# A change to a kernel

A Trainium2 kernel in raw Bass for eight cores. Each change is traced through the code before it is run; then its result is given, and at the end why.

## The kernel

This version passes the check below.

~~~python
from contextlib import ExitStack
import numpy as np
import concourse.bass as bass
from concourse import mybir
F32 = mybir.dt.float32
F32R = mybir.dt.float32r
I32 = mybir.dt.int32
ALU = mybir.AluOpType
ACT = mybir.ActivationFunctionType
AXIS = mybir.AxisListType
CORES = 8
P = 128
FIELDS = 32
DIM = 64
HID = 64
DIRECT = 64
OUT = HID + DIRECT
N = 512
SPT = N // DIM
HALF = FIELDS // 2
GATHERS = FIELDS * SPT // P
X_ROWS = 2 * FIELDS
GROUPS = P // FIELDS
RIGHTS = FIELDS // GROUPS
UNIT = RIGHTS // 2
LEFTS = HID // FIELDS
PLAIN = (0, 0)
SPLIT = ((0, UNIT), (1, 0), (1, UNIT))
NSPLIT = len(SPLIT)
PLAINS = UNIT // 2
MIXED = UNIT - PLAINS
FIRST = 1
OTHERS = slice(0, NSPLIT, 2)
LEFT0_STEP = 4
X_SLOTS = 3
OTHER_SLOTS = 2
STACK_SLOTS = 2
PAIR_TILES = 2
SPREAD = 2
ALONE = 2 * PAIR_TILES
SETS = ((2, 3, 4), (5, 6, 7))
SET_AT = (2, 8)
PAIR_ROWS = HALF * PAIR_TILES
STACK = 3 * PAIR_ROWS
FIRST_GATHERS = 14
EARLY_GATHERS = 21
EARLY_WRITES = 6
SET_WRITES = 10
WRITE_AHEAD = 8
LATE = (0, 2, 3, 5, 7, 9, 11)
WARM = 7
KIND_ALONE = UNIT
KIND_STACK = UNIT + 1
FIRST_KINDS = UNIT + 1
KINDS = FIRST_KINDS + PAIR_TILES
def build(nc, ids, table, spreads, w0_pairs, w0_stacks, w1_blocks, W_top1, W_top2, columns, dense, out):
    S = dense.shape[1]
    DENSE = dense.shape[0]
    TILES = S // SPT
    H1, H2 = W_top1.shape[1], W_top2.shape[1]
    M1, M2 = H1 // P, H2 // P
    LOW = DIRECT + DENSE
    assert FIELDS * 2 == HID == DIM and HALF * SPT == P and TILES % PAIR_TILES == 0
    assert M1 == 2 * LEFTS and M2 == 2 and LOW <= P and EARLY_GATHERS + LATE[-1] == GATHERS * TILES
    x_dram = nc.dram_tensor("x_rows", (TILES, X_ROWS, N), F32, kind="Internal").ap()
    with ExitStack() as ctx:
        def sb(name, shape, dt=F32):
            return ctx.enter_context(nc.sbuf_tensor(name, shape, dt))
        def ps(name, shape):
            return ctx.enter_context(nc.psum_tensor(name, shape, F32))
        def sem(name):
            return ctx.enter_context(nc.semaphore(name))
        id_base = sb("id_base", [P, GATHERS * TILES + GATHERS], I32)
        table_rows = sb("table_rows", [P, GATHERS * TILES], I32)
        rows = sb("rows", [P, TILES, GATHERS, DIM])
        xrot = sb("xrot", [P, X_SLOTS, RIGHTS, N])
        xoth = sb("xoth", [P, OTHER_SLOTS, N])
        turns = sb("turns", [P, UNIT + 2, P])
        xt = sb("xt", [FIELDS, SPREAD, N])
        xlow = sb("xlow", [P, N])
        xhigh = sb("xhigh", [P, N])
        z0 = sb("z0", [P, UNIT, N])
        za = sb("za", [PAIR_TILES * FIELDS, N])
        za_early = sb("za_early", [FIELDS, SPREAD, N])
        zq = sb("zq", [P, N])
        zqh = sb("zqh", [P, N], F32R)
        zql = sb("zql", [P, N], F32R)
        zps = sb("zps", [P, STACK_SLOTS, N], F32R)
        zp = sb("zp", [P, PLAINS, N])
        zmh = sb("zmh", [P, MIXED, N], F32R)
        zml = sb("zml", [P, MIXED, N], F32R)
        z = sb("z", [P, NSPLIT, UNIT, N])
        zh = sb("zh", [P, NSPLIT, UNIT, N], F32R)
        zl = sb("zl", [P, NSPLIT, UNIT, N], F32R)
        sum_low = sb("sum_low", [P, S])
        sum_high = sb("sum_high", [P, S])
        w0 = sb("w0", [P, KINDS, OUT])
        wp = sb("wp", [P, PAIR_TILES, OUT], F32R)
        w1p = sb("w1p", [P, UNIT, OUT])
        w1mh = sb("w1mh", [P, MIXED, OUT], F32R)
        w1ml = sb("w1ml", [P, MIXED, OUT], F32R)
        w1h = sb("w1h", [P, NSPLIT, UNIT, OUT], F32R)
        w1l = sb("w1l", [P, NSPLIT, UNIT, OUT], F32R)
        cols = sb("cols", [P, columns.shape[1]])
        hA = sb("hA", [P, M1, S])
        hB = sb("hB", [P, M2, S])
        yrow = sb("yrow", [1, S])
        flat = z[:, :, :, :].rearrange("p i j n -> p i (j n)")
        w0_ab = flat[:, 1, 0:2 * FIRST_KINDS * OUT].rearrange("p (e k o) -> p e k o", e=2, k=FIRST_KINDS)
        w1s = flat[:, 2, 0:NSPLIT * UNIT * OUT].rearrange("p (i j o) -> p i j o", i=NSPLIT, j=UNIT)
        w0_st = hA[:, :, :].rearrange("p m s -> p (m s)").rearrange("p (e k o) -> p e k o", e=2, k=PAIR_TILES)
        flat_rows = rows[:, :, :, :].rearrange("p t g d -> p (t g d)")
        wA = flat_rows[:, 0:2 * H1].rearrange("p (k n) -> p k n", k=2)
        wB = flat_rows[:, 2 * H1:2 * H1 + M1 * H2].rearrange("p (m n) -> p m n", m=M1)
        x32 = zps[:, 0:SPREAD, :].bitcast(F32)
        bias0 = cols[:, 0:1]
        bias1 = cols[:, 1:2]
        biasA = cols[:, 2:2 + M1]
        biasB = cols[:, 2 + M1:2 + M1 + M2]
        wC = cols[:, 2 + M1 + M2:2 + M1 + 2 * M2]
        y0 = ps("y0", [P, N])
        other = ps("other", [P, N])
        y1 = ps("y1", [P, 2, N])
        topA = ps("topA", [P, LEFTS + MIXED, N])
        left = topA[:, 0:LEFTS, :]
        spread = [[y1[:, 0, :], y1[:, 1, :], topA[:, LEFTS, :], topA[:, LEFTS + 1, :]],
                  [y1[:, 1, :], topA[:, 1, :], y1[:, 1, :], topA[:, 1, :]]]
        turned = [y1[0:FIELDS, 0, :], y1[0:FIELDS, 1, :]]
        zm = topA[:, LEFTS:LEFTS + MIXED, :]
        def first_layer(t):
            return y1[:, 1, :] if t == 1 else y0[:]
        ids_in = sem("ids_in")
        rows_known = sem("rows_known")
        gathered = [sem(f"gathered{t}") for t in range(TILES)]
        x_written = [sem(f"x_written{t}") for t in range(TILES)]
        w0_in = sem("w0_in")
        cols_in = sem("cols_in")
        w1_in = [sem(f"w1_in{i}") for i in range(2)]
        w1p_in = sem("w1p_in")
        top_in = sem("top_in")
        w0_stack_in = sem("w0_stack_in")
        w0_folded = sem("w0_folded")
        stack_folded = sem("stack_folded")
        wp_high = sem("wp_high")
        wp_low = sem("wp_low")
        w1_high = sem("w1_high")
        w1_low = sem("w1_low")
        spreads_in = sem("spreads_in")
        x32_in = [sem(f"x32_in{t}") for t in range(SPREAD)]
        zeros_made = sem("zeros_made")
        t_spread = sem("t_spread")
        t_copied = sem("t_copied")
        x_spread = sem("x_spread")
        x_copied = sem("x_copied")
        x_first_in = [sem(f"x_first_in{s}") for s in range(X_SLOTS)]
        x_second_in = [sem(f"x_second_in{s}") for s in range(X_SLOTS)]
        other_in = [sem(f"other_in{s}") for s in range(OTHER_SLOTS)]
        other_ready = sem("other_ready")
        alone_in = [sem(f"alone_in{t}") for t in range(ALONE)]
        alone_made = sem("alone_made")
        alone_late_made = sem("alone_late_made")
        set_in = sem("set_in")
        set_made = sem("set_made")
        set_high = sem("set_high")
        set_low = sem("set_low")
        stack_in = [sem(f"stack_in{s}") for s in range(STACK_SLOTS)]
        left_ready = [sem(f"left_ready{i}") for i in range(LEFTS)]
        z0_made = sem("z0_made")
        plain_made = sem("plain_made")
        z_made = [sem(f"z_made{i}") for i in range(NSPLIT)]
        z_high = [sem(f"z_high{i}") for i in range(NSPLIT)]
        z_low = [sem(f"z_low{i}") for i in range(NSPLIT)]
        l0_done = sem("l0_done")
        plain_done = sem("plain_done")
        mixed_made = sem("mixed_made")
        mixed_high = sem("mixed_high")
        mixed_low = sem("mixed_low")
        mixed_high_done = sem("mixed_high_done")
        mixed_low_done = sem("mixed_low_done")
        w1m_high = sem("w1m_high")
        w1m_low = sem("w1m_low")
        high_done = [sem(f"high_done{i}") for i in range(NSPLIT)]
        low_done = [sem(f"low_done{i}") for i in range(NSPLIT)]
        direct_relu = sem("direct_relu")
        direct_summed = sem("direct_summed")
        last_relu = sem("last_relu")
        last_summed = sem("last_summed")
        hA_mm = sem("hA_mm")
        hA_ready = [sem(f"hA_ready{e}") for e in range(2)]
        hB_mm = sem("hB_mm")
        hB_ready = sem("hB_ready")
        y_mm = sem("y_mm")
        y_ready = sem("y_ready")
        y_out = sem("y_out")
        X_LOADS = GROUPS * 16
        OTHER_LOADS = GROUPS * 16
        STACK_LOADS = 3 * 16
        LEFT_PARTS = (2, 4)
        LOWER, UPPER = range(GROUPS // 2), range(GROUPS // 2, GROUPS)
        LAST = TILES - 1
        block = ctx.enter_context(nc.Block())
        def at_least(eng, s, value):
            if value > 0:
                eng.wait_ge(s, value)
        def view(ap, offset, dims):
            return bass.AP(ap.tensor, ap.offset + offset, [list(ap.ap[0])] + [list(d) for d in dims])
        def x_rows(t, row, dims):
            return bass.AP(x_dram.tensor, x_dram.offset + (t * X_ROWS + row) * N, [list(d) for d in dims])
        def set_pairs_before(k):
            return sum(len(s) for s in SETS[:k])
        def first_loads(t):
            return (t // X_SLOTS + (1 if t % X_SLOTS >= SPREAD else 0)) * X_LOADS
        def second_loads(t):
            return (t // X_SLOTS + 1) * X_LOADS
        def load_x(eng, t, halves, groups=range(GROUPS)):
            s = t % X_SLOTS
            for h in halves:
                for g in groups:
                    src = x_rows(t, RIGHTS * g + UNIT * h, [[N, FIELDS], [1, UNIT * N]])
                    eng.dma_start(
                        xrot[FIELDS * g:FIELDS * (g + 1), s, UNIT * h:UNIT * (h + 1), :].rearrange("p j n -> p (j n)"),
                        src).then_inc((x_second_in if h else x_first_in)[s], 16)
        def load_x32(eng, t, g):
            mine = slice(HALF * g, HALF * (g + 1))
            eng.dma_start(x32[mine, t, :].rearrange("f (s d) -> f s d", d=DIM), rows[:, t, g, :]).then_inc(x32_in[t], 16)
        def other_loads(t):
            return t // OTHER_SLOTS * OTHER_LOADS
        def load_alone(eng, t):
            g = FIELDS * (t - SPREAD)
            for part, row in ((xlow, 0), (xhigh, HALF)):
                eng.dma_start(part[g:g + FIELDS, :],
                              x_rows(t, row, [[N, FIELDS], [1, N]])).then_inc(alone_in[t], 16)
        def write_x(eng, t, copy):
            dst = x_rows(t, copy * FIELDS, [[DIM, P], [HALF * N, GATHERS], [1, DIM]])
            eng.dma_start(dst, rows[:, t, :, :]).then_inc(x_written[t], 16)
        def load_other(eng, t, groups=range(GROUPS)):
            for g in groups:
                eng.dma_start(xoth[FIELDS * g:FIELDS * (g + 1), t % OTHER_SLOTS, :],
                              x_rows(t, LEFT0_STEP * g, [[N, FIELDS], [1, N]])).then_inc(other_in[t % OTHER_SLOTS], 16)
        @block.gpsimd
        def _(pool):
            pool.wait_ge(ids_in, 16)
            nc.gpsimd.tensor_tensor(
                table_rows[:].rearrange("p (t g) -> p t g", g=GATHERS),
                id_base[:, 0:GATHERS * TILES].rearrange("p (t g) -> p t g", g=GATHERS),
                view(id_base[:], GATHERS * TILES, [[0, TILES], [1, GATHERS]]),
                ALU.add).then_inc(rows_known, 1)
            pool.wait_ge(rows_known, 1)
            def gather(n):
                t, g = divmod(n, GATHERS)
                pool.indirect_dma_start(
                    out=rows[:, t, g, :], out_offset=None, in_=table,
                    in_offset=bass.IndirectOffsetOnAxis(ap=table_rows[:, n:n + 1], axis=0),
                ).then_inc(gathered[t], 16)
            def low1(i, t):
                pool.wait_ge(z_high[i], t + 1)
                at_least(pool, low_done[i], t)
                nc.gpsimd.tensor_tensor(zl[:, i, :, :], z[:, i, :, :], zh[:, i, :, :].bitcast(F32),
                                        ALU.subtract).then_inc(z_low[i], 1)
            def products_alone_late():
                for t in range(SPREAD, ALONE):
                    pool.wait_ge(alone_in[t], 32)
                mine = slice(0, PAIR_TILES * FIELDS)
                nc.gpsimd.tensor_tensor(za[:], xlow[mine, :], xhigh[mine, :], ALU.mult).then_inc(alone_late_made, 1)
            def products_set(k):
                pool.wait_ge(set_in, 32 * set_pairs_before(k + 1))
                if k:
                    pool.wait_ge(set_high, k)
                    pool.wait_ge(set_low, k)
                mine = slice(0, PAIR_ROWS * len(SETS[k]))
                nc.gpsimd.tensor_tensor(zq[mine, :], xlow[mine, :], xhigh[mine, :], ALU.mult).then_inc(set_made, 1)
            def low_set(k):
                pool.wait_ge(set_high, k + 1)
                if k:
                    for s in range(STACK_SLOTS):
                        used = [n for n in range(SETS[0][0], SETS[k][0]) if n % STACK_SLOTS == s]
                        pool.wait_ge(stack_in[s], len(used) * STACK_LOADS)
                mine = slice(0, PAIR_ROWS * len(SETS[k]))
                nc.gpsimd.tensor_tensor(zql[mine, :], zq[mine, :], zqh[mine, :].bitcast(F32),
                                        ALU.subtract).then_inc(set_low, 1)
            def gather_late(t):
                if t < len(LATE):
                    for n in range(LATE[t - 1], LATE[t]):
                        gather(EARLY_GATHERS + n)
            for n in range(FIRST_GATHERS):
                gather(n)
            pool.wait_ge(x_copied, UNIT * SPREAD)
            for n in range(FIRST_GATHERS, EARLY_GATHERS):
                gather(n)
            low1(FIRST, 0)
            low1(0, 0)
            products_alone_late()
            low1(2, 0)
            for t in range(1, TILES):
                low1(0, t)
                if t in SET_AT:
                    products_set(SET_AT.index(t))
                gather_late(t)
                if t < LAST:
                    low1(1, t)
                if t in SET_AT:
                    low_set(SET_AT.index(t))
                if t < LAST:
                    low1(2, t)
        @block.sync
        def _(sp):
            sp.dma_start(id_base[:], ids).then_inc(ids_in, 16)
            def load_set(k):
                for m, n in enumerate(SETS[k]):
                    g = PAIR_ROWS * m
                    both = [[N, HALF], [X_ROWS * N, PAIR_TILES], [1, N]]
                    sp.dma_start(xlow[g:g + PAIR_ROWS, :], x_rows(PAIR_TILES * n, 0, both)).then_inc(set_in, 16)
                    sp.dma_start(xhigh[g:g + PAIR_ROWS, :], x_rows(PAIR_TILES * n, HALF, both)).then_inc(set_in, 16)
            def stack_pair(n):
                k = next(k for k, s in enumerate(SETS) if n in s)
                g = PAIR_ROWS * SETS[k].index(n)
                s = n % STACK_SLOTS
                sp.wait_ge(set_high, k + 1)
                sp.wait_ge(set_low, k + 1)
                if n > SETS[0][0] + 1:
                    sp.wait_ge(l0_done, PAIR_TILES * (n - 1))
                for part, source in enumerate((zqh, zqh, zql)):
                    sp.dma_start(zps[PAIR_ROWS * part:PAIR_ROWS * (part + 1), s, :].bitcast(F32),
                                 source[g:g + PAIR_ROWS, :].bitcast(F32)).then_inc(stack_in[s], 16)
            sp.wait_ge(gathered[0], 16 * GATHERS)
            sp.wait_ge(zeros_made, 2)
            load_x32(sp, 0, 0)
            for copy in range(2):
                write_x(sp, 0, copy)
            sp.wait_ge(gathered[1], 16 * GATHERS)
            for g in range(GATHERS):
                load_x32(sp, 1, g)
            for copy in range(2):
                write_x(sp, 1, copy)
            sp.wait_ge(gathered[2], 16 * GATHERS)
            for copy in range(2):
                write_x(sp, 2, copy)
            sp.wait_ge(x_written[0], 32)
            load_x(sp, 0, [1])
            sp.wait_ge(gathered[3], 16 * GATHERS)
            for copy in range(2):
                write_x(sp, 3, copy)
            sp.wait_ge(x_written[2], 32)
            load_other(sp, 2)
            load_x(sp, 2, [0])
            load_alone(sp, 2)
            sp.wait_ge(x_written[3], 32)
            load_alone(sp, 3)
            sp.wait_ge(x_written[1], 32)
            load_x(sp, 1, [1])
            load_x(sp, 2, [1])
            for t in range(4, EARLY_WRITES):
                sp.wait_ge(gathered[t], 16 * GATHERS)
                for copy in range(2):
                    write_x(sp, t, copy)
            for t in range(TILES):
                if SET_WRITES <= t + WRITE_AHEAD < TILES:
                    sp.wait_ge(gathered[t + WRITE_AHEAD], 16 * GATHERS)
                    for copy in range(2):
                        write_x(sp, t + WRITE_AHEAD, copy)
                n = t // PAIR_TILES + 1
                if t % PAIR_TILES == 0 and ALONE <= PAIR_TILES * n < TILES:
                    stack_pair(n)
                if t + X_SLOTS < TILES:
                    u = t + X_SLOTS
                    sp.wait_ge(x_written[u], 32)
                    sp.wait_ge(other_ready, u - OTHER_SLOTS + 1)
                    load_other(sp, u)
                    if t + 1 in SET_AT:
                        k = SET_AT.index(t + 1)
                        for m in SETS[k]:
                            for v in range(PAIR_TILES * m, PAIR_TILES * (m + 1)):
                                sp.wait_ge(x_written[v], 32)
                        if k:
                            sp.wait_ge(set_made, k)
                        else:
                            sp.wait_ge(alone_late_made, 1)
                        load_set(k)
                    sp.wait_ge(plain_made, t + 1)
                    sp.wait_ge(mixed_made, t + 1)
                    sp.wait_ge(z_made[1], t + 1)
                    load_x(sp, u, [0])
                    if t == 0:
                        for w in range(EARLY_WRITES, SET_WRITES):
                            sp.wait_ge(gathered[w], 16 * GATHERS)
                            for copy in range(2):
                                write_x(sp, w, copy)
                    sp.wait_ge(z_made[0], t + 1)
                    sp.wait_ge(z_made[2], t + 1)
                    load_x(sp, u, [1])
                if t == TILES - X_SLOTS:
                    for u in range(TILES):
                        sp.wait_ge(x_written[u], 32)
                    sp.dma_start(sum_low[DIRECT:LOW, :], dense).then_inc(top_in, 16)
                    sp.dma_start(wA[0:LOW, 0, :], W_top1[0:LOW, :]).then_inc(top_in, 16)
                    sp.dma_start(wA[:, 1, :], W_top1[LOW:LOW + OUT, :]).then_inc(top_in, 16)
                    sp.dma_start(wB, W_top2.rearrange("(m p) n -> p m n", p=P)).then_inc(top_in, 16)
            sp.wait_ge(y_ready, 1)
            sp.dma_start(out.rearrange("b a -> a b"), yrow[0:1, :]).then_inc(y_out, 16)
            sp.wait_ge(y_out, 16)
        @block.scalar
        def _(act):
            def place_other(t):
                act.wait_ge(other_in[t % OTHER_SLOTS], other_loads(t))
                act.wait_ge(z0_made, UNIT * t)
                nc.scalar.activation(other[:], xoth[:, t % OTHER_SLOTS, :], ACT.Copy).then_inc(other_ready, 1)
            def hidden_out(t, i):
                act.wait_ge(l0_done, t + 1)
                if i == 0:
                    at_least(act, plain_made, t)
                    at_least(act, mixed_made, t)
                    at_least(act, z_made[0], t)
                else:
                    at_least(act, z_made[1], t)
                    at_least(act, z_made[2], t)
                pieces = ((0, 0, HID), (HID, 0, HID)) if i == 0 else tuple(
                    (FIELDS * g, FIELDS * (1 - g % 2), FIELDS) for g in range(GROUPS))
                for dst, h, n in pieces:
                    nc.scalar.activation(left[dst:dst + n, i, :], first_layer(t)[DIRECT + h:DIRECT + h + n, :], ACT.Relu,
                                         bias=bias0[DIRECT + h:DIRECT + h + n, :]).then_inc(left_ready[i], 1)
            def direct_out(t):
                act.wait_ge(l0_done, t + 1)
                nc.scalar.activation(first_layer(t)[0:DIRECT, :], first_layer(t)[0:DIRECT, :], ACT.Relu,
                                     bias=bias0[0:DIRECT, :]).then_inc(direct_relu, 1)
            def last_out(t):
                act.wait_ge(low_done[NSPLIT - 1], t + 1)
                nc.scalar.activation(y1[:, t % 2, :], y1[:, t % 2, :], ACT.Relu, bias=bias1).then_inc(last_relu, 1)
            def round1(i, t):
                act.wait_ge(z_made[i], t + 1)
                at_least(act, high_done[i], t)
                at_least(act, z_low[i], t)
                nc.scalar.activation(zh[:, i, :, :], z[:, i, :, :], ACT.Copy).then_inc(z_high[i], 1)
            def round_mixed(t):
                act.wait_ge(mixed_made, t + 1)
                at_least(act, mixed_high_done, t)
                at_least(act, mixed_low, t)
                nc.scalar.activation(zmh[:], zm, ACT.Copy).then_inc(mixed_high, 1)
            def round_set(k):
                act.wait_ge(set_made, k + 1)
                if k:
                    for s in range(STACK_SLOTS):
                        used = [n for n in range(SETS[0][0], SETS[k][0]) if n % STACK_SLOTS == s]
                        act.wait_ge(stack_in[s], len(used) * STACK_LOADS)
                rows_of = slice(0, PAIR_ROWS * len(SETS[k]))
                nc.scalar.activation(zqh[rows_of, :], zq[rows_of, :], ACT.Copy).then_inc(set_high, 1)
            def copy_spread(t, j):
                act.wait_ge(x_spread, UNIT * t + j + 1)
                nc.scalar.activation(xrot[:, t, j, :], spread[t][j], ACT.Copy).then_inc(x_copied, 1)
            def copy_turned(t):
                act.wait_ge(t_spread, t + 1)
                nc.scalar.activation(xt[:, t, :], turned[t], ACT.Copy).then_inc(t_copied, 1)
            act.dma_start(cols[:], columns).then_inc(cols_in, 16)
            act.wait_ge(zeros_made, 1)
            act.dma_start(turns[0:FIELDS, :, :], spreads).then_inc(spreads_in, 16)
            act.wait_ge(ids_in, 16)
            nc.scalar.activation(hB[:, 0, 0:1], id_base[:, 0:1].bitcast(F32), ACT.Copy)
            act.dma_start(w0_ab, w0_pairs).then_inc(w0_in, 16)
            act.wait_ge(gathered[0], 16 * GATHERS)
            act.wait_ge(zeros_made, 2)
            load_x32(act, 0, 1)
            act.dma_start(w1p[:], w1_blocks[:, 0, :, :]).then_inc(w1p_in, 16)
            act.dma_start(w1s[:, FIRST, :, :], w1_blocks[:, 1 + FIRST, :, :]).then_inc(w1_in[0], 16)
            act.dma_start(w0_st, w0_stacks).then_inc(w0_stack_in, 16)
            act.dma_start(w1s[:, OTHERS, :, :], w1_blocks[:, 1 + OTHERS.start:1 + OTHERS.stop:OTHERS.step, :, :]).then_inc(w1_in[1], 16)
            for j in range(UNIT):
                copy_spread(0, j)
            copy_turned(0)
            act.wait_ge(w1p_in, 16)
            nc.scalar.activation(w1mh[:], w1p[:, PLAINS:UNIT, :], ACT.Copy).then_inc(w1m_high, 1)
            act.wait_ge(w1_in[0], 16)
            nc.scalar.activation(w1h[:, FIRST, :, :], w1s[:, FIRST, :, :], ACT.Copy).then_inc(w1_high, 1)
            act.wait_ge(stack_folded, 1)
            nc.scalar.activation(wp[0:STACK, :, :], w0[0:STACK, KIND_STACK:KINDS, :], ACT.Copy).then_inc(wp_high, 1)
            act.wait_ge(w1_in[1], 16)
            nc.scalar.activation(w1h[:, OTHERS, :, :], w1s[:, OTHERS, :, :], ACT.Copy).then_inc(w1_high, 1)
            act.wait_ge(cols_in, 16)
            hidden_out(0, 0)
            copy_spread(1, 0)
            copy_spread(1, 1)
            direct_out(0)
            copy_spread(1, 2)
            copy_spread(1, 3)
            copy_turned(1)
            act.wait_ge(x_copied, UNIT * SPREAD)
            hidden_out(0, 1)
            round_mixed(0)
            round1(FIRST, 0)
            round1(0, 0)
            place_other(2)
            round1(2, 0)
            hidden_out(1, 0)
            direct_out(1)
            hidden_out(1, 1)
            for t in range(1, TILES):
                round1(0, t)
                round1(1, t)
                round_mixed(t)
                if t + 2 < TILES:
                    place_other(t + 2)
                round1(2, t)
                if t in SET_AT:
                    round_set(SET_AT.index(t))
                if t + 1 < TILES:
                    direct_out(t + 1)
                    hidden_out(t + 1, 0)
                    hidden_out(t + 1, 1)
                last_out(t - 1)
            last_out(LAST)
            for m in range(0, M1, 2):
                act.wait_ge(hA_mm, m + 1)
                nc.scalar.activation(hA[:, m, :], topA[:, m, 0:S], ACT.Relu,
                                     bias=biasA[:, m:m + 1]).then_inc(hA_ready[0], 1)
            for m in range(M2):
                act.wait_ge(hB_mm, m + 1)
                nc.scalar.activation(hB[:, m, :], (y0 if m else other)[:, 0:S], ACT.Relu,
                                     bias=biasB[:, m:m + 1]).then_inc(hB_ready, 1)
            act.wait_ge(y_mm, 1)
            nc.scalar.activation(yrow[0:1, :], y1[0:1, 0, 0:S], ACT.Copy).then_inc(y_ready, 1)
        @block.vector
        def _(dve):
            def low_weights(units, n):
                dve.wait_ge(w1_high, n)
                nc.vector.tensor_tensor(w1l[:, units, :, :], w1s[:, units, :, :], w1h[:, units, :, :].bitcast(F32),
                                        ALU.subtract).then_inc(w1_low, 1)
            def low_stack():
                dve.wait_ge(wp_high, 1)
                mine = slice(PAIR_ROWS, 2 * PAIR_ROWS)
                nc.vector.tensor_tensor(wp[mine, :, :], w0[mine, KIND_STACK:KINDS, :], wp[mine, :, :].bitcast(F32),
                                        ALU.subtract).then_inc(wp_low, 1)
            def products_alone(t):
                dve.wait_ge(t_copied, t + 1)
                nc.vector.tensor_tensor(za_early[:, t, :], other[0:FIELDS, :], xt[:, t, :], ALU.mult).then_inc(alone_made, 1)
            def products0_start(t):
                dve.wait_ge(other_ready, t + 1)
                at_least(dve, l0_done, t)
                for j in range(UNIT):
                    dve.wait_ge(x_copied, UNIT * t + j + 1)
                    nc.vector.tensor_tensor(z0[:, j, :], other[:], xrot[:, t, j, :], ALU.mult).then_inc(z0_made, 1)
            def products0(t):
                s = t % X_SLOTS
                dve.wait_ge(x_first_in[s], first_loads(t))
                dve.wait_ge(other_ready, t + 1)
                dve.wait_ge(l0_done, t)
                nc.vector.tensor_tensor(z0[:], view(other[:], 0, [[0, UNIT], [1, N]]), xrot[:, s, 0:UNIT, :],
                                        ALU.mult).then_inc(z0_made, UNIT)
            def operands(unit, t):
                i, first = unit
                s = t % X_SLOTS
                dve.wait_ge(left_ready[i], (t + 1) * LEFT_PARTS[i])
                if first:
                    dve.wait_ge(x_second_in[s], second_loads(t))
                elif t < SPREAD:
                    dve.wait_ge(x_copied, UNIT * (t + 1))
                else:
                    dve.wait_ge(x_first_in[s], first_loads(t))
                return view(left[:, i, :], 0, [[0, UNIT], [1, N]]), xrot[:, s, first:first + UNIT, :]
            def products_plain(t):
                hidden, x = operands(PLAIN, t)
                at_least(dve, plain_done, t)
                nc.vector.tensor_tensor(zp[:], hidden[:, 0:PLAINS, :], x[:, 0:PLAINS, :], ALU.mult).then_inc(plain_made, 1)
            def products_mixed(t):
                hidden, x = operands(PLAIN, t)
                at_least(dve, mixed_low, t)
                nc.vector.tensor_tensor(zm, hidden[:, PLAINS:UNIT, :], x[:, PLAINS:UNIT, :],
                                        ALU.mult).then_inc(mixed_made, 1)
            def low_mixed(t):
                dve.wait_ge(mixed_high, t + 1)
                at_least(dve, mixed_low_done, t)
                nc.vector.tensor_tensor(zml[:], zm, zmh[:].bitcast(F32), ALU.subtract).then_inc(mixed_low, 1)
            def products1(i, t):
                hidden, x = operands(SPLIT[i], t)
                at_least(dve, z_low[i], t)
                nc.vector.tensor_tensor(z[:, i, :, :], hidden, x, ALU.mult).then_inc(z_made[i], 1)
            def low1(i, t):
                dve.wait_ge(z_high[i], t + 1)
                at_least(dve, low_done[i], t)
                nc.vector.tensor_tensor(zl[:, i, :, :], z[:, i, :, :], zh[:, i, :, :].bitcast(F32),
                                        ALU.subtract).then_inc(z_low[i], 1)
            def sum_direct(t):
                dve.wait_ge(direct_relu, t + 1)
                nc.vector.reduce_sum(sum_low[0:DIRECT, t * SPT:(t + 1) * SPT],
                                     first_layer(t)[0:DIRECT, :].rearrange("p (a d) -> p a d", d=DIM),
                                     axis=AXIS.X).then_inc(direct_summed, 1)
            def sum_last(t):
                dve.wait_ge(last_relu, t + 1)
                nc.vector.reduce_sum(sum_high[:, t * SPT:(t + 1) * SPT],
                                     y1[:, t % 2, :].rearrange("p (a d) -> p a d", d=DIM),
                                     axis=AXIS.X).then_inc(last_summed, 1)
            nc.vector.memset(turns[:], 0.0).then_inc(zeros_made, 1)
            nc.vector.memset(x32, 0.0).then_inc(zeros_made, 1)
            nc.vector.memset(zq[:], 0.0).then_inc(zeros_made, 1)
            dve.wait_ge(w0_in, 16)
            nc.vector.tensor_tensor(w0[:, 0:FIRST_KINDS, :], w0_ab[:, 0, :, :], w0_ab[:, 1, :, :], ALU.add).then_inc(w0_folded, 1)
            dve.wait_ge(w0_folded, 1)
            nc.vector.tensor_copy(w0[0:FIELDS, 0, :], w0_ab[0:FIELDS, 0, 0, :]).then_inc(w0_folded, 1)
            products0_start(0)
            products_alone(0)
            dve.wait_ge(w1m_high, 1)
            nc.vector.tensor_tensor(w1ml[:], w1p[:, PLAINS:UNIT, :], w1mh[:].bitcast(F32), ALU.subtract).then_inc(w1m_low, 1)
            low_weights(FIRST, 1)
            dve.wait_ge(w0_stack_in, 16)
            nc.vector.tensor_tensor(w0[:, KIND_STACK:KINDS, :], w0_st[:, 0, :, :], w0_st[:, 1, :, :],
                                    ALU.add).then_inc(stack_folded, 1)
            low_stack()
            low_weights(OTHERS, 2)
            products_plain(0)
            products_mixed(0)
            products0_start(1)
            products_alone(1)
            sum_direct(0)
            products1(FIRST, 0)
            products1(0, 0)
            low_mixed(0)
            dve.wait_ge(w1_low, 2)
            products1(2, 0)
            for t in range(1, TILES):
                if t + 1 < TILES:
                    products0(t + 1)
                sum_direct(t)
                products1(0, t)
                products_plain(t)
                if t > 1:
                    sum_last(t - 2)
                products1(1, t)
                products_mixed(t)
                products1(2, t)
                low_mixed(t)
            sum_last(LAST - 1)
            low1(1, LAST)
            low1(2, LAST)
            sum_last(LAST)
            for m in range(1, M1, 2):
                dve.wait_ge(hA_mm, m + 1)
                nc.vector.tensor_scalar(hA[:, m, :], topA[:, m, 0:S], biasA[:, m:m + 1], 0.0, op0=ALU.add,
                                        op1=ALU.max).then_inc(hA_ready[1], 1)
        @block.tensor
        def _(pe):
            def layer0(t):
                y = first_layer(t)
                if t == 1:
                    pe.wait_ge(t_copied, SPREAD)
                elif t:
                    last_used = 1 if t == 2 else t
                    for i in range(LEFTS):
                        pe.wait_ge(left_ready[i], last_used * LEFT_PARTS[i])
                    pe.wait_ge(direct_summed, last_used)
                for j in range(UNIT):
                    pe.wait_ge(z0_made, UNIT * t + j + 1)
                    nc.tensor.matmul(y, w0[:, j, :], z0[:, j, :], start=(j == 0), stop=False)
                if t < SPREAD:
                    pe.wait_ge(alone_made, t + 1)
                    mm = nc.tensor.matmul(y, w0[0:HALF, KIND_ALONE, :], za_early[0:HALF, t, :], start=False, stop=True)
                elif t < ALONE:
                    pe.wait_ge(alone_late_made, 1)
                    mine = slice(FIELDS * (t - SPREAD), FIELDS * (t - SPREAD) + HALF)
                    mm = nc.tensor.matmul(y, w0[mine, KIND_ALONE, :], za[mine, :], start=False, stop=True)
                else:
                    n = t // PAIR_TILES
                    s = n % STACK_SLOTS
                    pe.wait_ge(stack_in[s], len([m for m in range(SETS[0][0], n + 1) if m % STACK_SLOTS == s]) * STACK_LOADS)
                    mm = nc.tensor.matmul(y, wp[0:STACK, t % PAIR_TILES, :], zps[0:STACK, s, :], start=False, stop=True)
                mm.then_inc(l0_done, 1)
            def layer1_plain(t):
                at_least(pe, last_summed, t - 1)
                if t == 1:
                    for i in range(LEFTS):
                        pe.wait_ge(left_ready[i], (t + 1) * LEFT_PARTS[i])
                    pe.wait_ge(direct_summed, t + 1)
                pe.wait_ge(plain_made, t + 1)
                for j in range(PLAINS):
                    mm = nc.tensor.matmul(y1[:, t % 2, :], w1p[:, j, :], zp[:, j, :], start=(j == 0), stop=False)
                mm.then_inc(plain_done, 1)
            def mixed_highs(t):
                pe.wait_ge(mixed_high, t + 1)
                for j in range(MIXED):
                    for w in (w1mh, w1ml):
                        mm = nc.tensor.matmul(y1[:, t % 2, :], w[:, j, :], zmh[:, j, :], start=False, stop=False)
                mm.then_inc(mixed_high_done, 1)
            def mixed_lows(t):
                pe.wait_ge(mixed_low, t + 1)
                for j in range(MIXED):
                    mm = nc.tensor.matmul(y1[:, t % 2, :], w1mh[:, j, :], zml[:, j, :], start=False, stop=False)
                mm.then_inc(mixed_low_done, 1)
            def layer1_high(i, t):
                pe.wait_ge(z_high[i], t + 1)
                for j in range(UNIT):
                    for w in (w1h, w1l):
                        mm = nc.tensor.matmul(y1[:, t % 2, :], w[:, i, j, :], zh[:, i, j, :], start=False, stop=False)
                mm.then_inc(high_done[i], 1)
            def layer1_low(i, t):
                pe.wait_ge(z_low[i], t + 1)
                for j in range(UNIT):
                    mm = nc.tensor.matmul(y1[:, t % 2, :], w1h[:, i, j, :], zl[:, i, j, :], start=False,
                                          stop=(i == NSPLIT - 1 and j == UNIT - 1))
                mm.then_inc(low_done[i], 1)
            def spread_x(t):
                pe.wait_ge(x32_in[t], GATHERS * 16)
                if t:
                    pe.wait_ge(z0_made, UNIT * t)
                    pe.wait_ge(alone_made, t)
                nc.tensor.matmul(other[:], turns[:, 0, :], x32[:, t, :], start=True, stop=True).then_inc(other_ready, 1)
                for j in range(UNIT):
                    if t:
                        pe.wait_ge(x_copied, (2, 4, 5, 6)[j])
                    nc.tensor.matmul(spread[t][j], turns[:, 1 + j, :], x32[:, t, :], start=True, stop=True).then_inc(x_spread, 1)
                pe.wait_ge(x_copied, (1, 7)[t])
                nc.tensor.matmul(turned[t], turns[:, 1 + UNIT, 0:FIELDS], x32[:, t, :], start=True, stop=True).then_inc(t_spread, 1)
            pe.wait_ge(zeros_made, 3)
            pe.wait_ge(ids_in, 16)
            for _ in range(WARM):
                nc.tensor.matmul(y1[:, 1, :], zq[:, 0:OUT], zq[:], start=True, stop=True)
            pe.wait_ge(spreads_in, 16)
            spread_x(0)
            pe.wait_ge(w0_folded, 2)
            layer0(0)
            spread_x(1)
            pe.wait_ge(w1p_in, 16)
            layer1_plain(0)
            layer0(1)
            pe.wait_ge(w1m_low, 1)
            mixed_highs(0)
            pe.wait_ge(w1_low, 1)
            layer1_high(FIRST, 0)
            pe.wait_ge(w1_low, 2)
            layer1_high(0, 0)
            mixed_lows(0)
            layer1_low(FIRST, 0)
            layer1_high(2, 0)
            for t in range(1, TILES):
                if t + 1 == ALONE:
                    pe.wait_ge(wp_low, 1)
                if t + 1 < TILES:
                    layer0(t + 1)
                if t == 1:
                    layer1_low(0, 0)
                layer1_plain(t)
                layer1_low(2, t - 1)
                layer1_high(0, t)
                layer1_high(1, t)
                layer1_low(0, t)
                mixed_highs(t)
                layer1_high(2, t)
                mixed_lows(t)
                if t == LAST:
                    pe.wait_ge(top_in, 4 * 16)
                    pe.wait_ge(direct_summed, TILES)
                    pe.wait_ge(plain_made, TILES)
                    pe.wait_ge(mixed_low, TILES)
                    for i in range(NSPLIT):
                        pe.wait_ge(z_made[i], TILES)
                    for m in range(M1):
                        nc.tensor.matmul(topA[:, m, 0:S], wA[0:LOW, 0, m * P:(m + 1) * P], sum_low[0:LOW, :],
                                         start=True, stop=False)
                layer1_low(1, t)
            layer1_low(2, LAST)
            pe.wait_ge(last_summed, TILES)
            for m in range(M1):
                nc.tensor.matmul(topA[:, m, 0:S], wA[:, 1, m * P:(m + 1) * P], sum_high[:], start=False,
                                 stop=True).then_inc(hA_mm, 1)
            for a in range(M1):
                pe.wait_ge(hA_ready[a % 2], a // 2 + 1)
                for m in range(M2):
                    mm = nc.tensor.matmul((y0 if m else other)[:, 0:S], wB[:, a, m * P:(m + 1) * P], hA[:, a, :],
                                          start=(a == 0), stop=(a == M1 - 1))
                    if a == M1 - 1:
                        mm.then_inc(hB_mm, 1)
            for m in range(M2):
                pe.wait_ge(hB_ready, m + 1)
                mm = nc.tensor.matmul(y1[0:1, 0, 0:S], wC[:, m:m + 1], hB[:, m, :],
                                      start=(m == 0), stop=(m == M2 - 1))
            mm.then_inc(y_mm, 1)
def pair_fields():
    g, q = (a.reshape(P, 1) for a in np.unravel_index(np.arange(P), (GROUPS, FIELDS)))
    j = np.arange(UNIT).reshape(1, UNIT)
    left = np.broadcast_to((LEFT0_STEP * g + q) % FIELDS, (P, UNIT))
    right = (RIGHTS * g + j + q) % FIELDS
    r, tile = (a.reshape(P, 1) for a in np.unravel_index(np.arange(P) % PAIR_ROWS, (HALF, PAIR_TILES)))
    mine = (tile == np.arange(PAIR_TILES).reshape(1, PAIR_TILES)) & (np.arange(P).reshape(P, 1) < STACK)
    alone = q < HALF
    left = np.concatenate([left, np.where(alone, q, FIELDS), np.where(mine, r, FIELDS)], axis=1)
    right = np.concatenate([right, np.where(alone, q + HALF, FIELDS), np.where(mine, r + HALF, FIELDS)], axis=1)
    return left, right
def kernel(**inputs):
    import concourse.bacc as bacc
    from concourse.bass_utils import run_bass_kernel_spmd
    a = {name: np.asarray(value) for name, value in inputs.items()}
    ids, dense = a["ids"], a["dense_ctx"]
    B = ids.shape[0]
    S = B // CORES
    TILES = S // SPT
    tables = [a[f"tbl_{f}"] for f in range(FIELDS)]
    table = np.concatenate(tables, axis=0)
    starts = np.cumsum([0] + [t.shape[0] for t in tables[:-1]]).astype(np.int32)
    base = np.repeat(starts.reshape(GATHERS, HALF), SPT, axis=1).T
    def direct_first(w):
        return np.concatenate([w[HID:], w[:HID]], axis=0)
    w0 = direct_first(a["L0_rec_w0"]).reshape(OUT, FIELDS, FIELDS)
    w0 = np.pad(w0, ((0, 0), (0, 1), (0, 1))).transpose(1, 2, 0)
    left, right = pair_fields()
    both = np.stack([w0[left, right], w0[right, left]], axis=1)
    w0_pairs = np.ascontiguousarray(both[:, :, :FIRST_KINDS])
    w0_stacks = np.ascontiguousarray(both[:, :, FIRST_KINDS:])
    w1 = a["L0_rec_w1"].reshape(OUT, HID, FIELDS).transpose(1, 2, 0)
    g, q = (v.reshape(P, 1) for v in np.unravel_index(np.arange(P), (GROUPS, FIELDS)))
    j = np.arange(UNIT).reshape(1, UNIT)
    units = [w1[FIELDS * ((g + i) % LEFTS) + q, (RIGHTS * g + first + j + q) % FIELDS] for i, first in (PLAIN,) + SPLIT]
    w1_blocks = np.ascontiguousarray(np.stack(units, axis=1))
    m = np.arange(P)
    turned = [(LEFT0_STEP * (m // FIELDS) + m) % FIELDS] + [(RIGHTS * (m // FIELDS) + k + m) % FIELDS for k in range(UNIT)] + [(HALF + m) % FIELDS]
    spreads = np.stack([np.arange(FIELDS).reshape(FIELDS, 1) == f for f in turned], axis=1).astype(np.float32)
    W1 = a["W_top1"]
    W_top1 = np.concatenate([W1[:DIRECT], W1[DIRECT + OUT:], W1[DIRECT:DIRECT + OUT]], axis=0)
    W_top2 = np.ascontiguousarray(a["W_top2"])
    columns = np.concatenate([direct_first(a["L0_rec_b0"]).reshape(P, 1), a["L0_rec_b1"].reshape(P, 1),
                              a["b_top1"].reshape(-1, P).T, a["b_top2"].reshape(-1, P).T,
                              a["W_top3"].reshape(-1, P).T], axis=1)
    columns = np.ascontiguousarray(columns)
    maps = []
    for core in range(CORES):
        mine = slice(core * S, (core + 1) * S)
        by_row = ids[mine].reshape(TILES, SPT, GATHERS, HALF).transpose(3, 1, 0, 2).reshape(P, TILES * GATHERS)
        maps.append({"in_ids": np.ascontiguousarray(np.concatenate([by_row, base], axis=1)),
                     "in_table": table, "in_spreads": spreads, "in_w0": w0_pairs, "in_w0_stacks": w0_stacks, "in_w1": w1_blocks, "in_W_top1": W_top1,
                     "in_W_top2": W_top2, "in_columns": columns,
                     "in_dense": np.ascontiguousarray(dense[mine].T)})
    nc = bacc.Bacc("TRN2", target_bir_lowering=False)
    aps = {name: nc.dram_tensor(name, v.shape, mybir.dt.from_np(v.dtype), kind="ExternalInput").ap()
           for name, v in maps[0].items()}
    out = nc.dram_tensor("out_y", (S, 1), F32, kind="ExternalOutput").ap()
    build(nc, aps["in_ids"], aps["in_table"], aps["in_spreads"], aps["in_w0"], aps["in_w0_stacks"], aps["in_w1"], aps["in_W_top1"], aps["in_W_top2"],
          aps["in_columns"], aps["in_dense"], out)
    r = run_bass_kernel_spmd(nc, maps, core_ids=list(range(CORES)))
    return np.concatenate([r.results[core]["out_y"] for core in range(CORES)], axis=0)
~~~

## The check

Each version is built for the chip and then run in the instruction-level simulator with its race detector on. The run must end, and the outputs must be finite and agree with the reference within bounds. A version can fail by a data race, a semaphore race, a deadlock, NaN or inf, wrong values, a read of memory that it has not written, or a refusal by the build. The simulator fills memory that was never written with NaN and refuses most reads of bytes that still belong to an earlier tile.

## Change 1, to the kernel above

~~~diff
--- before.py
+++ after.py
@@ -43,11 +43,11 @@
 PAIR_ROWS = HALF * PAIR_TILES
 STACK = 3 * PAIR_ROWS
 FIRST_GATHERS = 14
-EARLY_GATHERS = 21
+EARLY_GATHERS = 28
 EARLY_WRITES = 6
 SET_WRITES = 10
 WRITE_AHEAD = 8
-LATE = (0, 2, 3, 5, 7, 9, 11)
+LATE = (0, 1, 2, 3, 4)
 WARM = 7
 KIND_ALONE = UNIT
 KIND_STACK = UNIT + 1
@@ -109,6 +109,7 @@
         w0_ab = flat[:, 1, 0:2 * FIRST_KINDS * OUT].rearrange("p (e k o) -> p e k o", e=2, k=FIRST_KINDS)
         w1s = flat[:, 2, 0:NSPLIT * UNIT * OUT].rearrange("p (i j o) -> p i j o", i=NSPLIT, j=UNIT)
         w0_st = hA[:, :, :].rearrange("p m s -> p (m s)").rearrange("p (e k o) -> p e k o", e=2, k=PAIR_TILES)
+        z_first = [z[:, 0, :, :], z[:, 1, :, :], z[:, 1, :, :]]
         flat_rows = rows[:, :, :, :].rearrange("p t g d -> p (t g d)")
         wA = flat_rows[:, 0:2 * H1].rearrange("p (k n) -> p k n", k=2)
         wB = flat_rows[:, 2 * H1:2 * H1 + M1 * H2].rearrange("p (m n) -> p m n", m=M1)
@@ -239,12 +240,6 @@
                               x_rows(t, LEFT0_STEP * g, [[N, FIELDS], [1, N]])).then_inc(other_in[t % OTHER_SLOTS], 16)
         @block.gpsimd
         def _(pool):
-            pool.wait_ge(ids_in, 16)
-            nc.gpsimd.tensor_tensor(
-                table_rows[:].rearrange("p (t g) -> p t g", g=GATHERS),
-                id_base[:, 0:GATHERS * TILES].rearrange("p (t g) -> p t g", g=GATHERS),
-                view(id_base[:], GATHERS * TILES, [[0, TILES], [1, GATHERS]]),
-                ALU.add).then_inc(rows_known, 1)
             pool.wait_ge(rows_known, 1)
             def gather(n):
                 t, g = divmod(n, GATHERS)
@@ -253,8 +248,8 @@
                     in_offset=bass.IndirectOffsetOnAxis(ap=table_rows[:, n:n + 1], axis=0),
                 ).then_inc(gathered[t], 16)
             def low1(i, t):
-                pool.wait_ge(z_high[i], t + 1)
-                at_least(pool, low_done[i], t)
+                pool.wait_ge(z_high[i], t)
+                at_least(pool, low_done[i], t - 1)
                 nc.gpsimd.tensor_tensor(zl[:, i, :, :], z[:, i, :, :], zh[:, i, :, :].bitcast(F32),
                                         ALU.subtract).then_inc(z_low[i], 1)
             def products_alone_late():
@@ -287,10 +282,7 @@
             pool.wait_ge(x_copied, UNIT * SPREAD)
             for n in range(FIRST_GATHERS, EARLY_GATHERS):
                 gather(n)
-            low1(FIRST, 0)
-            low1(0, 0)
             products_alone_late()
-            low1(2, 0)
             for t in range(1, TILES):
                 low1(0, t)
                 if t in SET_AT:
@@ -359,7 +351,8 @@
                     for copy in range(2):
                         write_x(sp, t + WRITE_AHEAD, copy)
                 n = t // PAIR_TILES + 1
-                if t % PAIR_TILES == 0 and ALONE <= PAIR_TILES * n < TILES:
+                stacked = t % PAIR_TILES == 0 and ALONE <= PAIR_TILES * n < TILES
+                if stacked and t + X_SLOTS >= TILES:
                     stack_pair(n)
                 if t + X_SLOTS < TILES:
                     u = t + X_SLOTS
@@ -380,6 +373,8 @@
                     sp.wait_ge(mixed_made, t + 1)
                     sp.wait_ge(z_made[1], t + 1)
                     load_x(sp, u, [0])
+                    if stacked:
+                        stack_pair(n)
                     if t == 0:
                         for w in range(EARLY_WRITES, SET_WRITES):
                             sp.wait_ge(gathered[w], 16 * GATHERS)
@@ -423,12 +418,15 @@
                 nc.scalar.activation(first_layer(t)[0:DIRECT, :], first_layer(t)[0:DIRECT, :], ACT.Relu,
                                      bias=bias0[0:DIRECT, :]).then_inc(direct_relu, 1)
             def last_out(t):
-                act.wait_ge(low_done[NSPLIT - 1], t + 1)
+                if t:
+                    act.wait_ge(low_done[NSPLIT - 1], t)
+                else:
+                    act.wait_ge(high_done[NSPLIT - 1], 1)
                 nc.scalar.activation(y1[:, t % 2, :], y1[:, t % 2, :], ACT.Relu, bias=bias1).then_inc(last_relu, 1)
             def round1(i, t):
                 act.wait_ge(z_made[i], t + 1)
-                at_least(act, high_done[i], t)
-                at_least(act, z_low[i], t)
+                act.wait_ge(high_done[i], t)
+                at_least(act, z_low[i], t - 1)
                 nc.scalar.activation(zh[:, i, :, :], z[:, i, :, :], ACT.Copy).then_inc(z_high[i], 1)
             def round_mixed(t):
                 act.wait_ge(mixed_made, t + 1)
@@ -484,10 +482,7 @@
             act.wait_ge(x_copied, UNIT * SPREAD)
             hidden_out(0, 1)
             round_mixed(0)
-            round1(FIRST, 0)
-            round1(0, 0)
             place_other(2)
-            round1(2, 0)
             hidden_out(1, 0)
             direct_out(1)
             hidden_out(1, 1)
@@ -569,11 +564,16 @@
                 nc.vector.tensor_tensor(zml[:], zm, zmh[:].bitcast(F32), ALU.subtract).then_inc(mixed_low, 1)
             def products1(i, t):
                 hidden, x = operands(SPLIT[i], t)
-                at_least(dve, z_low[i], t)
-                nc.vector.tensor_tensor(z[:, i, :, :], hidden, x, ALU.mult).then_inc(z_made[i], 1)
+                if t == 0 and i == 2:
+                    dve.wait_ge(high_done[FIRST], 1)
+                if t == 1:
+                    for m in ((0,), (2,), range(NSPLIT))[i]:
+                        dve.wait_ge(high_done[m], 1)
+                at_least(dve, z_low[i], t - 1)
+                nc.vector.tensor_tensor(z[:, i, :, :] if t else z_first[i], hidden, x, ALU.mult).then_inc(z_made[i], 1)
             def low1(i, t):
-                dve.wait_ge(z_high[i], t + 1)
-                at_least(dve, low_done[i], t)
+                dve.wait_ge(z_high[i], t)
+                at_least(dve, low_done[i], t - 1)
                 nc.vector.tensor_tensor(zl[:, i, :, :], z[:, i, :, :], zh[:, i, :, :].bitcast(F32),
                                         ALU.subtract).then_inc(z_low[i], 1)
             def sum_direct(t):
@@ -588,6 +588,12 @@
                                      axis=AXIS.X).then_inc(last_summed, 1)
             nc.vector.memset(turns[:], 0.0).then_inc(zeros_made, 1)
             nc.vector.memset(x32, 0.0).then_inc(zeros_made, 1)
+            dve.wait_ge(ids_in, 16)
+            nc.vector.tensor_tensor(
+                table_rows[:].rearrange("p (t g) -> p t g", g=GATHERS),
+                id_base[:, 0:GATHERS * TILES].rearrange("p (t g) -> p t g", g=GATHERS),
+                view(id_base[:], GATHERS * TILES, [[0, TILES], [1, GATHERS]]),
+                ALU.add).then_inc(rows_known, 1)
             nc.vector.memset(zq[:], 0.0).then_inc(zeros_made, 1)
             dve.wait_ge(w0_in, 16)
             nc.vector.tensor_tensor(w0[:, 0:FIRST_KINDS, :], w0_ab[:, 0, :, :], w0_ab[:, 1, :, :], ALU.add).then_inc(w0_folded, 1)
@@ -681,14 +687,20 @@
                 for j in range(MIXED):
                     mm = nc.tensor.matmul(y1[:, t % 2, :], w1mh[:, j, :], zml[:, j, :], start=False, stop=False)
                 mm.then_inc(mixed_low_done, 1)
+            def layer1_first(i):
+                pe.wait_ge(z_made[i], 1)
+                for j in range(UNIT):
+                    mm = nc.tensor.matmul(y1[:, 0, :], w1s[:, i, j, :], z_first[i][:, j, :], start=False,
+                                          stop=(i == NSPLIT - 1 and j == UNIT - 1))
+                mm.then_inc(high_done[i], 1)
             def layer1_high(i, t):
-                pe.wait_ge(z_high[i], t + 1)
+                pe.wait_ge(z_high[i], t)
                 for j in range(UNIT):
                     for w in (w1h, w1l):
                         mm = nc.tensor.matmul(y1[:, t % 2, :], w[:, i, j, :], zh[:, i, j, :], start=False, stop=False)
                 mm.then_inc(high_done[i], 1)
             def layer1_low(i, t):
-                pe.wait_ge(z_low[i], t + 1)
+                pe.wait_ge(z_low[i], t)
                 for j in range(UNIT):
                     mm = nc.tensor.matmul(y1[:, t % 2, :], w1h[:, i, j, :], zl[:, i, j, :], start=False,
                                           stop=(i == NSPLIT - 1 and j == UNIT - 1))
@@ -719,22 +731,19 @@
             layer0(1)
             pe.wait_ge(w1m_low, 1)
             mixed_highs(0)
-            pe.wait_ge(w1_low, 1)
-            layer1_high(FIRST, 0)
+            layer1_first(FIRST)
+            layer1_first(0)
+            mixed_lows(0)
+            layer1_first(2)
             pe.wait_ge(w1_low, 2)
-            layer1_high(0, 0)
-            mixed_lows(0)
-            layer1_low(FIRST, 0)
-            layer1_high(2, 0)
             for t in range(1, TILES):
                 if t + 1 == ALONE:
                     pe.wait_ge(wp_low, 1)
                 if t + 1 < TILES:
                     layer0(t + 1)
-                if t == 1:
-                    layer1_low(0, 0)
                 layer1_plain(t)
-                layer1_low(2, t - 1)
+                if t > 1:
+                    layer1_low(2, t - 1)
                 layer1_high(0, t)
                 layer1_high(1, t)
                 layer1_low(0, t)
~~~

### Trace

1. The diff, hunk by hunk.
 - Constants: `EARLY_GATHERS` 21 to 28, `LATE` to `(0, 1, 2, 3, 4)`.
 - New `z_first`: views of `z[:, 0]`, `z[:, 1]`, `z[:, 1]`.
 - Pool: loses the `table_rows` add. `low1` counts drop by one, and its tile-0 calls go.
 - SP: `stack_pair(n)` moves behind `load_x(sp, u, [0])`.
 - ACT: `last_out` and `round1` get new counts. The three tile-0 `round1` calls go, so `place_other(2)` follows `round_mixed(0)`.
 - DVE: `products1` gets `high_done` waits and writes `z_first`. `low1` counts drop, and the `table_rows` add arrives between two memsets.
 - PE: new `layer1_first`, lowered counts in `layer1_high` and `layer1_low`, reordered prologue, tile-0 lows dropped.

2. Gathers. `GATHERS` is 32*8/128 = 2, and 28 + 4 = 32 gives `TILES` = 16, as 21 + 11 did. The early part covers tiles 0 to 13. Trips t = 1..4 gather n = 28, 29, 30, 31. SP writes tile 14 at t = 6 and tile 15 at t = 7, behind `gathered`. SP at t = 0 needs tiles 6 to 9, all early. The gathers wait only on `x_copied` 8. This closes.

3. Index add on DVE. Is int32 legal and ordered there? DVE waits `ids_in` 16, both inputs start at partition 0, and the output is SBUF. The Trainium skill says VectorE computes in fp32, exact below 2^24. A table of that many 256-byte rows would be 4 GiB; the ids are not printed, but such a size is unlikely. Pool waits `rows_known` before its first gather. `zq` is still zeroed before `zeros_made` reaches 3.

4. `w1s` in `layer1_first`. Who filled it? ACT's DMAs signal `w1_in[0]` and `w1_in[1]`, and PE waits on neither here. DVE runs `low_weights(FIRST, 1)` and `low_weights(OTHERS, 2)` before any `products1`, behind `w1_high` 1 and 2, the second of which ACT raises after both `w1_in` waits. PE's `z_made[i]` wait therefore carries the order. The operands are all F32, and the output bank `y1[:, 0]` was opened by `layer1_plain(0)` with start=True.

5. Reuse of `z`. `w1s` takes 3*4*128 = 1536 of the 2048 columns of `z[:, 2]`; `w0_ab` takes 1280 of `z[:, 1]` and is read by DVE earlier. `products1(2, 0)` writes `z[:, 1]` after `high_done[FIRST]` 1, so unit 1's product has been used. At t = 1, unit 0 waits `high_done[0]`, unit 1 waits `high_done[2]`, and unit 2, which overwrites `w1s`, waits all three. ACT's reads of `w1s` precede `w1_high`, already awaited by DVE. Closed.

6. Counts. With tile 0 omitted, tile t is number t on `z_high`, `z_low` and `low_done`, and number t + 1 on `z_made` and `high_done`.
 - t = 1: `round1` waits `z_made` 2 and `high_done` 1; `low1` waits `z_high` 1; `layer1_low` waits `z_low` 1.
 - t = 8: `round1` waits `high_done` 8 and `z_low` 7; `products1` waits `z_low` 7.
 - t = 15: DVE's `low1` waits `z_high` 15, after `products1(1, 15)` waited `z_low[1]` 14, so Pool's increments come first.
 - `last_out(0)` waits `high_done[2]` 1, the last write of bank `y1[:, 0]`; `last_out(15)` waits `low_done[2]` 15, which the 14 loop calls plus the final one reach.

7. Prologue deadlock? PE's `layer1_first(FIRST)` needs `z_made[1]`; DVE makes it and `z_made[0]`, then `low_mixed(0)`, then waits `high_done[1]`. PE does FIRST, 0, `mixed_lows(0)`, then 2. No cycle appears.

8. `stack_pair`. The trips are t = 2, 4, ..., 12 for n = 2..7, all with t + 3 < 16, so the first call site never fires. At t = 2 it waits `set_high` 1 and `set_low` 1, whose producers in trip 2 need nothing SP issues later. `stack_pair(4)` at t = 6 precedes ACT's `round_set(1)` at t = 8. `l0_done` still guards slot reuse. Closed.

9. The removed ACT rounds took waits with them. Before, `place_other(2)` followed `round1(FIRST, 0)` and `round1(0, 0)`, which waited `z_made[1]` and `z_made[0]`. DVE raises these after `products0_start(1)`, `products_alone(1)` and `sum_direct(0)`. What did that order? `place_other(2)` writes the PSUM bank `other` with `nc.scalar.activation(other[:], xoth[...])`, behind `other_in[0]` 64 and `z0_made` UNIT*2 = 8.

10. Readers of `other` before that write. `products0_start(1)` reads it four times, and its last read raises `z0_made` to 8. The next DVE instruction is `products_alone(1)`: `nc.vector.tensor_tensor(za_early[:, t, :], other[0:FIELDS, :], xt[:, t, :], ...)`. It also reads `other` and raises `alone_made`, not `z0_made`. So `z0_made` 8 says nothing about this read.

11. Does another ACT wait now cover it? The candidates ahead of `place_other(2)`:
 - `copy_turned(1)` waits `t_spread` 2, and is itself what `products_alone(1)` waits for.
 - `hidden_out(0, 1)` waits `l0_done` 1; its `z_made` waits at t = 0 are skipped.
 - `round_mixed(0)` waits `mixed_made` 1, raised before `products0_start(1)` begins.
 - `other_in[0]` comes from `load_other(sp, 2)`, behind `x_written[2]`; nothing from DVE that follows `products_alone(1)` there.
 None follows `products_alone(1)`, and ACT waits on `alone_made` nowhere.

12. The two are therefore unordered: ACT overwrites all 128 partitions of `other` while DVE may be reading partitions 0 to 31 of the same bank. The Trainium skill names two engines on one bank and quadrant at once as a collision, reads included. If ACT is already held at `z0_made`, it is released just as the read becomes next on DVE. Later trips are not affected: `products0(t)` raises `z0_made` after its only read.

13. Forecast. Counts, aliases and the stack move hold. The removed rounds took the only edge between `products_alone(1)` and `place_other(2)`, so a write and a read of `other` stand unordered on every schedule. It falls in the prologue, before any wrong output could be compared. A data race on a PSUM bank is the expected first failure.

Verdict before the run: it fails with a data race (chance of passing: 6 in 100).

### Result

The version failed with a data race.

~~~text
PsumBankConflict: PSUM bank conflict (core 0): Activation WRITE(other) and the earlier DVE READ(other) both use PSUM bank 1, partitions 0-31, and nothing orders them: the earlier instruction is DVE instruction #23 and engine Activation is only synchronized with DVE instructions through #22.
Prior Instruction I-1362 : DVE TensorTensor wait:S[t_copied]>=2 out=[dt.float32@za_early_set+512:[[1024, 32], [1, 512]]] in=[dt.float32@other_set:[[512, 32], [1, 512]], dt.float32@xt_set+512:[[1024, 32], [1, 512]]] op=AluOpType.mult  update:S[alone_made]++1
Current Instruction I-763 : ACT Activation wait:S[z0_made]>=8 out=[dt.float32@other_set:[[512, 128], [1, 512]]] in=[dt.float32@xoth_set:[[1024, 128], [1, 512]], 0, 1, 0] func=ActivationFunctionType.Copy  update:S[other_ready]++1
~~~

## Trying a fix

Steps 9 to 12 found it: ACT I-763, `place_other(2)`, is released by `z0_made` 8, DVE instruction #22, while `products_alone(1)`, #23, still reads `other` in bank 1. The repair can give that write an edge from `alone_made` 2; only this prologue call needs it.

~~~diff
--- before.py
+++ after.py
@@ -483,4 +483,5 @@
             hidden_out(0, 1)
             round_mixed(0)
+            act.wait_ge(alone_made, SPREAD)
             place_other(2)
             hidden_out(1, 0)
~~~

`alone_made` reaches 2 only when the second `products_alone` has finished, so both early reads of `other` precede ACT's write. DVE gets there on `t_copied` 2, which ACT raised before this wait, and on `l0_done` 1, so no cycle forms. Exactly two increments exist, so the count cannot overshoot. The remaining risk is a second fault hidden by the first, in the lowered tile counts or the reuse of `z`; recounting both shows none. Chance of passing: 88 in 100.

The patched version passed the check.

The run confirms that the patched version passes the check; it was not run on a chip. The wait cures the fault and gives up only the unsafe overlap: ACT may be held until `products_alone(1)` ends. Another place to mend, untested, is moving `place_other(2)` behind `hidden_out(1, 0)`, whose wait for `z_made[0]` 1 also follows that read. No hunk of change 1 was tested alone.

## Why change 1 failed

A semaphore count orders only what precedes the increment that reaches it. Later instructions of the same engine stay open, so the overwriting engine needs a wait on an increment that the last reader raises, or on one that is ordered after that reader, on whichever engine it is raised.

In the original kernel `round1(FIRST, 0)` and `round1(0, 0)` stood before `place_other(2)`. Their `z_made` waits are met only by DVE products issued after `products_alone(1)`, so they also carried this order.

A chip would be exposed too: the Trainium skill's PSUM page says that two engines on one bank and quadrant at once raise a collision error, and that a colliding read mostly gets wrong data; a write that collided only with a read landed intact there. The read might also see tile 2's values. Whether the two overlap in a given run on a chip was not measured.

The trace in hindsight. The forecast was right. Steps 9 to 12 decided it, with step 10 naming the pair of accesses. Step 11's claim that ACT waits on `alone_made` "nowhere" holds in the failing version. Step 4 holds too: DVE runs both `low_weights` calls before any `products1`, behind `w1_high` 1 and 2, so `z_made[i]` covers PE's reads of `w1s`. One sentence of step 2 is false as worded, "The gathers wait only on `x_copied` 8": the first 14 wait only on `rows_known`, and the last four also stand behind `low1(0, t)` in Pool's queue. Its conclusion that the gathers close is not changed by this. Step 6's counts recount correctly: 14 loop calls plus one give 15. The pass of the patched version settles the doubts on counts, the `w1s` alias and the `stack_pair` move as far as the simulator reaches.

To carry over. When a change deletes instructions from one engine's queue, list the waits deleted with them and check each later read or write on that engine against every access it must follow, including one that raises a different semaphore from the one awaited.
